# A change to a kernel

A Trainium2 kernel in raw Bass. Each change is traced through the code before it is run; then its result is given, and at the end why.

## The inputs

From the reference program:

~~~python
kernel_name = 'mk_decoder_postln_d2_seqx_r4_07c817'
~~~

The reference program's inputs, by name, type and shape:

~~~text
x: float32 [16, 256, 256]
ctx_1024: float32 [16, 256, 256]
L0_attn_wq: float32 [256, 64]
L0_attn_bq: float32 [64]
L0_attn_wqc: float32 [64, 128]
L0_attn_bqc: float32 [128]
L0_attn_wqr: float32 [256, 128]
L0_attn_bqr: float32 [128]
L0_attn_wkv: float32 [256, 64]
L0_attn_bkv: float32 [64]
L0_attn_wkr: float32 [256, 128]
L0_attn_bkr: float32 [128]
L0_attn_wkc: float32 [64, 128]
L0_attn_bkc: float32 [128]
L0_attn_wv: float32 [64, 256]
L0_attn_bv: float32 [256]
L0_attn_wo: float32 [256, 256]
L0_attn_bo: float32 [256]
L0_xattn_wq: float32 [256, 256]
L0_xattn_wk: float32 [256, 256]
L0_xattn_wv: float32 [256, 256]
L0_xattn_wo: float32 [256, 256]
L0_ffn_w_gate: float32 [1024, 256]
L0_ffn_w_up: float32 [1024, 256]
L0_ffn_w_down: float32 [256, 1024]
L1_attn_norm_scale: float32 [256]
L1_attn_in_w: float32 [512, 256]
L1_attn_in_b: float32 [512]
L1_attn_dw_w: float32 [256, 1, 3]
L1_attn_dw_b: float32 [256]
L1_attn_pw_w: float32 [256, 256]
L1_attn_pw_b: float32 [256]
L1_attn_f_win: float32 [64, 256]
L1_attn_f_wout: float32 [256, 64]
L1_attn_f_logA: float32 [64]
L1_attn_f_B: float32 [64]
L1_attn_f_C: float32 [64]
L1_attn_f_logdt: float32 []
L1_attn_b_win: float32 [64, 256]
L1_attn_b_wout: float32 [256, 64]
L1_attn_b_logA: float32 [64]
L1_attn_b_B: float32 [64]
L1_attn_b_C: float32 [64]
L1_attn_b_logdt: float32 []
L1_attn_out_w: float32 [256, 256]
L1_attn_out_b: float32 [256]
L1_xattn_W_q: float32 [256, 256]
L1_xattn_b_q: float32 [256]
L1_xattn_W_k: float32 [256, 256]
L1_xattn_b_k: float32 [256]
L1_xattn_W_v: float32 [256, 256]
L1_xattn_b_v: float32 [256]
L1_ffn_w1_w: float32 [1024, 256]
L1_ffn_w1_s: float32 [1024]
L1_ffn_w2_w: float32 [1024, 256]
L1_ffn_w2_s: float32 [1024]
L1_ffn_h1_w: float32 [1024, 1024]
L1_ffn_h1_s: float32 [1024]
L1_ffn_h2_w: float32 [1024, 1024]
L1_ffn_h2_s: float32 [1024]
L1_ffn_w3_w: float32 [256, 1024]
L1_ffn_w3_s: float32 [256]
~~~

## The kernel

This version passes the check below. Parts that the changes do not touch are left out, as marked.

~~~python
from contextlib import ExitStack
import numpy as np
import concourse.bass as bass
from concourse import mybir
P = 128
B, S, D = 16, 256, 256
TT = S // P
DT = D // P
H, HD = 16, 16
PAIRS = H // 2
SLOT = P // 2
QUAD = SLOT // HD
# ... lines 13 to 17 left out
INNER = 1024
IT = INNER // P
# ... lines 20 to 24 left out
ROUND = 1.5 * 2.0 ** 23
# ... lines 26 to 30 left out
AX = mybir.AxisListType
# ... lines 32 to 40 left out
        last = nc.tensor.matmul(out, l, r, start=start and n == 0, stop=stop and n == len(passes) - 1, **kw)
# ... lines 42 to 50 left out
def constants():
    ident = np.eye(P, dtype=np.float32)
# ... lines 53 to 65 left out
    return {
        "c_ones": ones.reshape(2 * H, PAIRS, 2, S),
        "c_ident": ident, "c_mask": mask, "c_rope": rope.astype(np.float32),
# ... lines 69 to 99 left out
def rstd_steps(nc, core, pool, mean_ready, rstd_ready, j, tiles, with_offset=False):
    pool.wait_ge(mean_ready, j + 1)
    nc.gpsimd.tensor_tensor(core.shifted[:, 0:tiles], core.moments[:, 0:tiles, 1], core.eps[:, 0:tiles], ALU.add)
# ... lines 103 to 105 left out
    last = nc.gpsimd.tensor_tensor(core.rstd[:, 0:tiles], core.shifted[:, 0:tiles], core.minus_half[:, 0:tiles], ALU.pow)
    if with_offset:
        pool.drain()
        last = nc.gpsimd.tensor_tensor(core.offset[:, 0:tiles], core.minus_mean[:, 0:tiles], core.rstd[:, 0:tiles], ALU.mult)
    last.then_inc(rstd_ready, 1)
def tile_of(core, i, t):
    return core.X[:, i, t * D:(t + 1) * D]
def piped_attention(nc, core, w, ctx_dram, first):
    tag = "latent" if first else "cross"
    ps, ident, ident16, masks = core.ps, core.ident, core.ident16, core.masks
# ... lines 116 to 119 left out
    with ExitStack() as mem:
        def sb(name, shape, dt=F32):
            return mem.enter_context(nc.sbuf_tensor(f"{tag}_{name}", shape, dt))
# ... lines 123 to 138 left out
        with ExitStack() as staging:
            def raw(name, shape):
                return staging.enter_context(nc.sbuf_tensor(f"{tag}_raw_{name}", shape, F32))
# ... lines 142 to 198 left out
        if not first:
            quant_raw, quant_sums, quant_total = sb("quant_raw", [P, 2, 2, INNER]), sb("quant_sums", [P, 3, 2]), sb("quant_total", [P, 3, 2 * P])
# ... lines 201 to 248 left out
        with nc.Block() as block:
            @block.sync
            def _(sp):
# ... lines 252 to 285 left out
                def load_sequence(b):
                    sp.dma_start(core.X[:, b, :].rearrange("p (t d) -> p t d", d=D), core.x_dram[b].rearrange("(t p) d -> p t d", p=P)).then_inc(core.x_in[b // 2], 16)
# ... lines 288 to 334 left out
            def _(pe):
# ... lines 336 to 374 left out
                def turn_maxima(i, half):
# ... lines 376 to 379 left out
                    for t in range(TT):
                        last = nc.tensor.transpose(ps[0:2 * 8, SECOND_RING + n % 2, t * P:(t + 1) * P], f32(max_parts[:, half, t].rearrange("p n h -> p (n h)")), ident[:])
# ... lines 382 to 398 left out
                def turn_state(i):
# ... lines 400 to 409 left out
                    for c in range(DT):
                        for t in range(TT):
                            last = nc.tensor.transpose(halved(M1)[:, c, t * P:(t + 1) * P], core.X[:, i, t * D + c * P:t * D + (c + 1) * P], ident[:])
# ... lines 413 to 461 left out
                def turn_out(i, t):
# ... lines 463 to 468 left out
                    for g in range(QUADS):
                        last = nc.tensor.transpose(quarters(M0)[:, g, :], mixed_raw[:, g, t * P:(t + 1) * P], ident[:])
                    last.then_inc(out_turned, 1)
                def turn_mixed(i):
                    pe.wait_ge(normed, TT * i + TT)
                    for c in range(DT):
                        for t in range(TT):
                            last = nc.tensor.transpose(halved(M0)[:, c, t * P:(t + 1) * P], mixed[:, t].rearrange("p h d -> p (h d)")[:, c * P:(c + 1) * P], ident[:])
# ... lines 477 to 536 left out
            def _(act):
# ... lines 538 to 601 left out
                def sum_matrix(m):
                    act.wait_ge(quant_in[m % 2], 16 * (m // 2) + 16)
                    for u in range(2):
                        nc.scalar.activation(core.quant_flat[m][:, u * INNER:(u + 1) * INNER], quant_raw[:, m % 2, u], ACT.Abs, accum_out=quant_sums[:, m, u:u + 1]).then_inc(quant_summed, 1)
# ... lines 606 to 670 left out
            def _(pool):
# ... lines 672 to 679 left out
                def row_statistics(i):
                    tiles = slice(TT * (i % 2), TT * (i % 2 + 1))
                    pool.wait_ge(mean_ready, i + 1)
                    nc.gpsimd.tensor_tensor(core.shifted[:, tiles], core.moments[:, tiles, 1], core.eps[:, tiles], ALU.add)
# ... lines 684 to 687 left out
                    nc.gpsimd.tensor_tensor(core.offset[:, tiles], core.minus_mean[:, tiles], core.rstd[:, tiles], ALU.mult).then_inc(rstd_ready, 1)
                def signs_of(m):
                    pool.wait_ge(quant_scaled, m + 1)
                    for u in range(2):
                        half = quant_raw[:, m % 2, u]
                        nc.gpsimd.tensor_scalar(half, half, core.quant_inv[:, m:m + 1], ROUND, ALU.mult, ALU.add)
                        pool.drain()
                        nc.gpsimd.tensor_scalar(half, half, ROUND + 1.0, ROUND - 1.0, ALU.min, ALU.max)
                        pool.drain()
                        last = nc.gpsimd.tensor_scalar(core.quant_flat[m][:, u * INNER:(u + 1) * INNER], half, -ROUND, 1.0, ALU.add, ALU.mult)
# ... lines 698 to 711 left out
                def rotate(i):
# ... lines 713 to 716 left out
                    nc.gpsimd.tensor_tensor(roped, biased, rope[:, 0:1, :].to_broadcast([P, 2, S]), ALU.mult)
                    nc.gpsimd.tensor_tensor(turned_by[:], turned_by[:], rope[:, 1:2, :].to_broadcast([P, 2, S]), ALU.mult)
                    pool.drain()
                    nc.gpsimd.tensor_tensor(roped, roped, turned_by[:], ALU.add).then_inc(roped_ready, 1)
                def add_bias(i):
                    pool.wait_ge(xT_raw, i + 1)
                    rows = core.X[:, i, :].rearrange("p (t d) -> p t d", d=D)
                    nc.gpsimd.tensor_tensor(rows, rows, b_out[:].to_broadcast([P, TT, D]), ALU.add).then_inc(x_biased, 1)
# ... lines 725 to 743 left out
            def _(dve):
                def maxima(i, g, step):
# ... lines 746 to 753 left out
                    nc.vector.tensor_reduce(out, scores, AX.X, ALU.max, negate=True).then_inc(max_taken, 1)
# ... lines 755 to 792 left out
                def add_rows(i):
# ... lines 794 to 797 left out
                    nc.vector.tensor_add(core.rows[:, tiles], halved(M0), core.X[:, i, :].rearrange("p (t d) -> p t d", d=D)).then_inc(rows_added, 1)
# ... lines 799 to 810 left out
                def compare_piece(u):
# ... lines 812 to 815 left out
                    nc.vector.scalar_tensor_tensor(raw, raw, 1.0, f32(rounded[:]), ALU.mult, ALU.not_equal, accum_out=core.differing[:, BASE + u:BASE + u + 1]).then_inc(piece_compared, 1)
                def scale_of_matrix(m):
                    dve.wait_ge(total_in, 16 * m + 16)
                    nc.vector.tensor_reduce(quant_mean[:, m:m + 1], quant_total[:, m, :], AX.X, ALU.add)
                    dve.drain()
                    nc.vector.tensor_scalar(core.quant_scale[:, m:m + 1], quant_mean[:, m:m + 1], 1.0 / (D * INNER), 1e-5, ALU.mult, ALU.max)
                    dve.drain()
                    nc.vector.reciprocal(core.quant_inv[:, m:m + 1], core.quant_scale[:, m:m + 1]).then_inc(quant_scaled, 1)
                def largest_of_state(i):
                    dve.wait_ge(normalized, i + 1)
                    nc.vector.tensor_reduce(core.x_max[:, i], core.X[:, i, :].rearrange("p (t d) -> p t d", d=D), AX.X, ALU.max, apply_absolute_value=True)
                for s in SLOTS:
                    if first and s == 1 - DEEP:
                        clear_rest()
                        dve.drain()
                    if first and s == -2:
                        dve.wait_ge(biases_in, BIASES)
                    if live(s + 1):
                        maxima(s + 1, 0, "A")
                    if live(s - 2):
                        add_rows(s - 2)
                    if live(s + 1):
                        maxima(s + 1, 0, "B")
                    if live(s + 2):
                        copy_values(s + 2)
                    if live(s + 1):
                        maxima(s + 1, 0, "C")
                    if first and live(s + 3):
                        heads_lo(s + 3)
                    if live(s + 1):
                        maxima(s + 1, 1, "A")
                    if live(s + DEEP):
                        state_lo(s + DEEP)
                    if live(s + 1):
                        maxima(s + 1, 1, "B")
                    if live(s - 1):
                        normalize_out(s - 1, 0)
                    if live(s + 1):
                        maxima(s + 1, 1, "C")
                        split_maxima(s + 1, 0)
                        maxima(s + 1, 2, "A")
                    if live(s - 1):
                        normalize_out(s - 1, 1)
                    compare_piece(piece_of(s, 0))
                    if live(s + 1):
                        maxima(s + 1, 2, "B")
                    if not first and live(s - 3):
                        largest_of_state(s - 3)
                    if not first and live(s + 3):
                        projected_lo(s + 3, 0, q_hi)
                    if matrix_at(s, 4) is not None:
                        scale_of_matrix(matrix_at(s, 4))
                    if live(s + 1):
                        maxima(s + 1, 2, "C")
                        maxima(s + 1, 3, "A")
                    if live(s - 1):
                        mixed_lo(s - 1)
                    compare_piece(piece_of(s, 1))
                    if live(s + 1):
                        maxima(s + 1, 3, "B")
                    if first and live(s + 5):
                        exchange(s + 5)
                    if not first and live(s + 3):
                        projected_lo(s + 3, 1, k_hi)
                    if live(s + 1):
                        maxima(s + 1, 3, "C")
                        split_maxima(s + 1, 1)
                    compare_piece(piece_of(s, 2))
def quantized_feed_forward(nc, core):
    ps = core.ps
    gate_w, up_w, down_w = core.quant_w
    w_scale = core.quant_scale
    TILES = B * TT
    with ExitStack() as mem:
        def sb(name, shape, dt=F32):
            return mem.enter_context(nc.sbuf_tensor(f"quant_{name}", shape, dt))
        def sem(name):
            return core.semaphore(f"quant_{name}")
# ... lines 894 to 900 stand in the diff
        x_measured, x_rounded, x_turned, xT_ready, in_scaled = (sem(n) for n in ("x_measured", "x_rounded", "x_turned", "xT_ready", "in_scaled"))
        gate_raw, up_raw, gated, hidden_ready, h_measured, h_rounded = (sem(n) for n in ("gate_raw", "up_raw", "gated", "hidden_ready", "h_measured", "h_rounded"))
        h_turned, hT_ready, down_raw, row_added = (sem(n) for n in ("h_turned", "hT_ready", "down_raw", "row_added"))
        mean_ready, rstd_ready, normalized = (sem(n) for n in ("mean_ready", "rstd_ready", "normalized"))
        GATE_BANK, UP_BANK, HT_BANK, XT_BANK, Y_BANK = 0, 2, 4, 6, 7
        def wide(b):
            return ps[:, b:b + 2, :].rearrange("p b n -> p (b n)")
        def turned_state():
            return ps[:, XT_BANK, :].rearrange("p (c s) -> p c s", s=S)
        with nc.Block() as block:
            @block.sync
            def _(sp):
                for dst, src in core.ssm_loads:
                    sp.dma_start(dst, src).then_inc(core.ssm_in, 16)
                for dst, src in core.to_stage:
                    sp.dma_start(dst, src).then_inc(core.weights_staged, 16)
            @block.tensor
            def _(pe):
                def turn_state(i):
                    pe.wait_ge(x_rounded, i + 1)
                    for c in range(DT):
                        for t in range(TT):
                            last = nc.tensor.transpose(turned_state()[:, c, t * P:(t + 1) * P], x_round[:, t, c * P:(c + 1) * P], core.ident[:])
                    last.then_inc(x_turned, 1)
                def expand(n, e, t, wt, base, done, freed):
                    if n >= 1:
                        pe.wait_ge(freed, n)
                    for half in range(2):
                        for c in range(DT):
                            last = nc.tensor.matmul(ps[:, base + half, :], x_qT[:, e, c, t * P:(t + 1) * P], wt[:, c, half * BANK:(half + 1) * BANK], start=c == 0, stop=c == DT - 1)
                    last.then_inc(done, 1)
                def gate_products(n, e, t):
                    expand(n, e, t, gate_w, GATE_BANK, gate_raw, gated)
                def up_products(n, e, t):
                    expand(n, e, t, up_w, UP_BANK, up_raw, hidden_ready)
# ... lines 936 to 942 stand in the diff
                    for c in range(IT):
                        last = nc.tensor.matmul(ps[:, Y_BANK, 0:D], h_qT[:, t, c, :], down_w[:, c, :], start=c == 0, stop=c == IT - 1)
                    last.then_inc(down_raw, 1)
                def pair_steps(j, last_pair):
                    for e in range(2):
                        for t in range(TT):
                            n, more = 2 * TT * j + TT * e + t, not (last_pair and e == 1)
                            if more:
# ... lines 951 to 959 stand in the diff
                                turn_state(2 * j + e + 2)
                turn_state(0)
                pe.wait_ge(xT_ready, 1)
                gate_products(0, 0, 0)
                up_products(0, 0, 0)
                turn_state(1)
                gate_products(1, 0, 1)
                up_products(1, 0, 1)
                for j in range(STEPS):
                    pair_steps(j, j == STEPS - 1)
            @block.scalar
            def _(act):
                def integers_of_state(i, e):
                    act.wait_ge(x_turned, i + 1)
                    nc.scalar.activation(x_qT[:, e], turned_state(), ACT.Copy, bias=-ROUND).then_inc(xT_ready, 1)
                def gate_tile(n, e, t, i):
                    if t == 0:
                        act.wait_ge(in_scaled, i + 1)
                    act.wait_ge(gate_raw, n + 1)
                    nc.scalar.activation(gate[:, t, :], wide(GATE_BANK), ACT.Silu, scale=in_scale[:, e, 0, t:t + 1]).then_inc(gated, 1)
                def integers_of_hidden(n, t):
                    act.wait_ge(h_turned, n + 1)
                    nc.scalar.activation(h_qT[:, t].rearrange("p c s -> p (c s)"), wide(HT_BANK), ACT.Copy, bias=-ROUND).then_inc(hT_ready, 1)
                def normalize(i, e):
                    act.wait_ge(rstd_ready, i + 1)
                    for t in range(TT):
                        n = TT * e + t
                        nc.scalar.activation(tile_of(core, i, t), core.rows[:, n, :], ACT.Identity, scale=core.rstd[:, n:n + 1], bias=core.offset[:, n:n + 1])
                integers_of_state(0, 0)
                gate_tile(0, 0, 0, 0)
                integers_of_state(1, 1)
                gate_tile(1, 0, 1, 0)
                for n in range(TILES):
                    i, t = divmod(n, TT)
                    if n + 2 < TILES:
                        gate_tile(n + 2, 1 - i % 2, t, i + 1)
                    integers_of_hidden(n, t)
                    if t == 0 and i + 2 < B:
                        integers_of_state(i + 2, i % 2)
                    if t == 0 and i >= 1:
                        normalize(i - 1, 1 - i % 2)
                normalize(B - 1, 1)
            @block.gpsimd
            def _(pool):
                def round_state(i, e, free):
                    pool.wait_ge(x_measured, 1 if i < B - 1 else 2)
                    if free is not None:
                        pool.wait_ge(x_turned, free)
                    for t in range(TT):
                        last = nc.gpsimd.tensor_scalar(x_round[:, t, :], tile_of(core, i, t), core.x_inv[:, i, t:t + 1], ROUND, ALU.mult, ALU.add)
                    last.then_inc(x_rounded, 1)
                def scale_inputs(i, e):
                    for n in range(2):
                        last = nc.gpsimd.tensor_scalar(in_scale[:, e, n], core.x_scale[:, i], w_scale[:, n:n + 1], None, ALU.mult)
                    last.then_inc(in_scaled, 1)
                def row_statistics(i, e):
                    tiles = slice(TT * e, TT * (e + 1))
                    pool.wait_ge(mean_ready, i + 1)
                    nc.gpsimd.tensor_tensor(core.shifted[:, tiles], core.moments[:, tiles, 1], core.eps[:, tiles], ALU.add)
                    nc.gpsimd.tensor_tensor(core.minus_mean[:, tiles], core.zeros[:, tiles], core.moments[:, tiles, 0], ALU.subtract)
                    pool.drain()
                    nc.gpsimd.tensor_tensor(core.rstd[:, tiles], core.shifted[:, tiles], core.minus_half[:, tiles], ALU.pow)
                    pool.drain()
# ... lines 1023 to 1029 stand in the diff
                def pair_steps(j, last_pair):
                    for e in range(2):
                        i = 2 * j + e
                        if not last_pair:
                            round_state(i + 2, e, i + 2)
                        round_hidden(TT * i + 1, 1)
                        if not last_pair:
                            scale_inputs(i + 2, e)
                        if not (last_pair and e == 1):
                            round_hidden(TT * i + 2, 0)
                        row_statistics(i, e)
                round_state(0, 0, None)
                scale_inputs(0, 0)
                round_state(1, 1, 1)
                scale_inputs(1, 1)
                round_hidden(0, 0)
                for j in range(STEPS):
                    pair_steps(j, j == STEPS - 1)
            @block.vector
            def _(dve):
                def scale_states(which):
                    nc.vector.tensor_scalar(core.x_scale[:, which], core.x_max[:, which], 1e-5, 1.0 / 127.0, ALU.max, ALU.mult)
                    dve.drain()
                    nc.vector.reciprocal(core.x_inv[:, which], core.x_scale[:, which]).then_inc(x_measured, 1)
# ... lines 1054 to 1064 stand in the diff
                    nc.vector.reciprocal(h_inv[:, one], h_scale[:, one]).then_inc(h_measured, 1)
                def add_row(n, i, e, t):
                    dve.wait_ge(down_raw, n + 1)
                    dve.wait_ge(out_scaled, n + 1)
                    nc.vector.scalar_tensor_tensor(core.rows[:, TT * e + t, :], ps[:, Y_BANK, 0:D], out_scale[:, t:t + 1],
                                                   tile_of(core, i, t), ALU.mult, ALU.add).then_inc(row_added, 1)
                def moments(i, e):
                    tiles = range(TT * e, TT * (e + 1))
                    dve.drain()
                    for n in tiles:
                        nc.vector.bn_stats(core.stats[:, n, :], core.rows[:, n, :])
                    dve.drain()
                    for n in tiles:
                        last = nc.vector.bn_aggr(core.moments[:, n, :], core.stats[:, n, :])
                    last.then_inc(mean_ready, 1)
                def finish_row(n):
                    i, t = divmod(n, TT)
                    add_row(n, i, i % 2, t)
                    if t == TT - 1:
                        moments(i, i % 2)
                nc.vector.memset(first_row[:], 0.0).then_inc(row_added, 1)
                scale_states(slice(0, B - 1))
                nc.vector.tensor_reduce(core.x_max[:, B - 1], core.X[:, B - 1, :].rearrange("p (t d) -> p t d", d=D), AX.X, ALU.max, apply_absolute_value=True)
                dve.drain()
                scale_states(slice(B - 1, B))
                dve.wait_ge(in_scaled, 1)
                for n in range(TILES):
                    i, t = divmod(n, TT)
                    if t == 0:
                        dve.wait_ge(in_scaled, i + 1)
# ... lines 1095 to 1101 stand in the diff
    ps = core.ps
    RMS_EPS, SMALL_A = 1e-6, 1e-6
    TAPS = 3
    ALL = slice(None)
    half = (slice(0, STATES), slice(STATES, P))
    with ExitStack() as mem:
        def sb(name, shape, dt=F32):
            return mem.enter_context(nc.sbuf_tensor(f"ssm_{name}", shape, dt))
        def sem(name):
            return core.semaphore(f"ssm_{name}")
        def pair(name, shape):
            return sb(name + "_hi", shape, F32R), sb(name + "_lo", shape, F32R)
        raw = core.ssm_raw
        norm_scale, in_b, dw_w, dw_b, pw_b, out_b = (raw[n] for n in ("norm_scale", "in_b", "dw_w", "dw_b", "pw_b", "out_b"))
        log_a, b_in, c_out, log_dt = (raw[n] for n in ("log_a", "b_in", "c_out", "log_dt"))
        gate_w, out_w, wout, taps_w = pair("gate_w", [P, DT, D]), pair("out_w", [P, DT, D]), pair("wout", [P, D]), pair("taps_w", [P, DT, TAPS, P])
        dt, neg_a, a_dt, decay, small, usual, denom, frac, drive, bias = (sb(n, [P, 1]) for n in (
            "dt", "neg_a", "a_dt", "decay", "small", "usual", "denom", "frac", "drive", "bias"))
        edges, constant_parts = sb("edges", [P, 2]), sb("constant_parts", [P, 1 + TAPS])
        with ExitStack() as folding:
            def fold_pair(name, shape):
                return tuple(folding.enter_context(nc.sbuf_tensor(f"ssm_{name}_{n}", shape, F32R)) for n in ("hi", "lo"))
            inner_w, pw_w, win, mixed_w = fold_pair("inner_w", [P, DT, D]), fold_pair("pw_w", [P, DT, D]), fold_pair("win", [P, DT, P]), fold_pair("mixed_w", [P, DT, TAPS, P])
            mixed_f = folding.enter_context(nc.sbuf_tensor("ssm_mixed_f", [P, DT, P], F32))
            params_exp, decay_in, decay_exp, drive_ready = (sem(n) for n in ("params_exp", "decay_in", "decay_exp", "drive_ready"))
            hi_done, lo_done, mixed_raw, mixed_hi, mixed_copied, mixed_ready, folded, folded_hi, constants_raw = (sem(n) for n in (
                "hi_done", "lo_done", "mixed_raw", "mixed_hi", "mixed_copied", "mixed_ready", "folded", "folded_hi", "constants_raw"))
            MIXED_BANK, FOLD_BANK, CONST_BANK = 0, 1, 3
            plain = [(raw["pw_w"][:], pw_w), (raw["win"][:], win), (raw["in_w"][:, :, 0:D], inner_w), (raw["out_w"][:], out_w)]
            with nc.Block() as block:
                @block.tensor
                def _(pe):
                    pe.wait_ge(lo_done, 2)
                    for m in range(DT):
                        for c in range(DT):
                            last = product(nc, ps[:, MIXED_BANK, m * P:(m + 1) * P], halves(pw_w, ALL, c, slice(m * P, (m + 1) * P)), halves(win, ALL, c), c == 0, c == DT - 1, skip_group_check=True)
                    last.then_inc(mixed_raw, 1)
                    pe.wait_ge(lo_done, 3)
                    pe.wait_ge(mixed_ready, 1)
                    for q in range(DT):
                        for m in range(DT):
                            last = product(nc, ps[:, FOLD_BANK + q, 0:TAPS * P], halves(inner_w, ALL, m, slice(q * P, (q + 1) * P)), halves(mixed_w, ALL, m), m == 0, m == DT - 1)
                        last.then_inc(folded, 1)
                    pe.wait_ge(mixed_copied, 1)
                    for n, (left, right) in enumerate([(raw["win"][:, c, :], pw_b[:, c:c + 1]) for c in range(DT)] + [(mixed_f[:, m, :], dw_b[:, m:m + 1]) for m in range(DT)]):
                        nc.tensor.matmul(ps[:, CONST_BANK, 0:1], left, right, start=n == 0, stop=n == 2 * DT - 1, skip_group_check=True)
                    for tap in range(TAPS):
                        for m in range(DT):
                            for n in range(2):
                                last = nc.tensor.matmul(ps[:, CONST_BANK, 1 + tap:2 + tap], f32(mixed_w[n][:, m, tap, :]), in_b[:, m:m + 1], start=m == 0 and n == 0, stop=m == DT - 1 and n == 1, skip_group_check=True)
                    last.then_inc(constants_raw, 1)
                @block.scalar
                def _(act):
                    act.wait_ge(core.ssm_in, core.SSM_IN)
                    for src, (hi, _) in plain[0:3]:
                        nc.scalar.copy(hi[:], src).then_inc(hi_done, 1)
                    nc.scalar.activation(dt[:], log_dt[:], ACT.Exp)
                    nc.scalar.activation(neg_a[:], log_a[:], ACT.Exp).then_inc(params_exp, 1)
                    act.wait_ge(mixed_raw, 1)
                    for m in range(DT):
                        for tap in range(TAPS):
                            last = nc.scalar.activation(mixed_w[0][:, m, tap, :], ps[:, MIXED_BANK, m * P:(m + 1) * P], ACT.Copy, scale=dw_w[:, m, tap:tap + 1])
                    last.then_inc(mixed_hi, 1)
                    nc.scalar.copy(mixed_f[:].rearrange("p c n -> p (c n)"), ps[:, MIXED_BANK, 0:DT * P]).then_inc(mixed_copied, 1)
                    act.wait_ge(decay_in, 1)
                    nc.scalar.activation(decay[:], a_dt[:], ACT.Exp, scale=-1.0).then_inc(decay_exp, 1)
                    for src, (hi, _) in plain[3:]:
                        nc.scalar.copy(hi[:], src).then_inc(hi_done, 1)
                    for c in range(DT):
                        nc.scalar.activation(gate_w[0][:, c], raw["in_w"][:, c, D:2 * D], ACT.Copy, scale=norm_scale[:, c:c + 1])
                    nc.scalar.activation(wout[0][:], raw["wout"][:], ACT.Copy, scale=c_out[:]).then_inc(hi_done, 1)
                    for q in range(DT):
                        act.wait_ge(folded, q + 1)
                        nc.scalar.activation(taps_w[0][:, q].rearrange("p a n -> p (a n)"), ps[:, FOLD_BANK + q, 0:TAPS * P], ACT.Copy, scale=norm_scale[:, q:q + 1]).then_inc(folded_hi, 1)
                @block.vector
                def _(dve):
# ... lines 1178 to 1187 left out
                    nc.vector.tensor_scalar(usual[:], small[:], -1.0, 1.0, ALU.mult, ALU.add)
                    dve.drain()
                    nc.vector.scalar_tensor_tensor(denom[:], neg_a[:], -1.0, usual[:], ALU.mult, ALU.mult)
# ... lines 1191 to 1197 left out
                    for m in range(DT):
                        for tap in range(TAPS):
                            last = nc.vector.scalar_tensor_tensor(mixed_w[1][:, m, tap, :], ps[:, MIXED_BANK, m * P:(m + 1) * P], dw_w[:, m, tap:tap + 1], f32(mixed_w[0][:, m, tap, :]), ALU.mult, ALU.subtract)
                    last.then_inc(mixed_ready, 1)
                    dve.wait_ge(decay_exp, 1)
                    nc.vector.scalar_tensor_tensor(frac[:], decay[:], -1.0, denom[:], ALU.add, ALU.mult)
                    nc.vector.tensor_mul(small[:], small[:], dt[:])
                    dve.drain()
                    nc.vector.scalar_tensor_tensor(frac[:], frac[:], usual[:], small[:], ALU.mult, ALU.add)
# ... lines 1207 to 1211 left out
                    for c in range(DT):
                        nc.vector.scalar_tensor_tensor(gate_w[1][:, c], raw["in_w"][:, c, D:2 * D], norm_scale[:, c:c + 1], f32(gate_w[0][:, c]), ALU.mult, ALU.subtract)
                    nc.vector.scalar_tensor_tensor(wout[1][:], raw["wout"][:], c_out[:], f32(wout[0][:]), ALU.mult, ALU.subtract)
                    for q in range(DT):
                        dve.wait_ge(folded_hi, q + 1)
                        nc.vector.scalar_tensor_tensor(taps_w[1][:, q].rearrange("p a n -> p (a n)"), ps[:, FOLD_BANK + q, 0:TAPS * P], norm_scale[:, q:q + 1], f32(taps_w[0][:, q]).rearrange("p a n -> p (a n)"), ALU.mult, ALU.subtract)
# ... lines 1218 to 1220 left out
                    nc.vector.tensor_reduce(bias[:], constant_parts[:], AX.X, ALU.add)
                    nc.vector.tensor_scalar(edges[:], constant_parts[:, 1:1 + TAPS:TAPS - 1], drive[:], -1.0, ALU.mult, ALU.mult)
# ... lines 1223 to 1230 left out
        gate, gated = paired(sb, "gate", [P, DT, S]), paired(sb, "gated", [P, DT, S])
# ... lines 1232 to 1237 left out
        XT_BANK, Z_BANK, U_BANK, Y_BANK, O_BANK = 0, 1, 3, 5, 7
# ... lines 1239 to 1245 left out
        def state(i):
            return core.X[:, i, :].rearrange("p (t d) -> p t d", d=D)
        with nc.Block() as block:
            @block.tensor
            def _(pe):
                def turn_state(i):
# ... lines 1252 to 1254 left out
                    for c in range(DT):
                        for t in range(TT):
                            last = nc.tensor.transpose(halved(XT_BANK)[:, c, t * P:(t + 1) * P], normed[:, TT * (i % 2) + t, c * P:(c + 1) * P], core.ident[:])
# ... lines 1258 to 1300 left out
            def _(act):
# ... lines 1302 to 1320 left out
                def gate_inner(i):
# ... lines 1322 to 1324 left out
                    for c in range(DT):
                        last = nc.scalar.activation(gate[i % 2][:, c], halved(Z_BANK + i % 2)[:, c, :], ACT.Sigmoid, bias=in_b[:, DT + c:DT + c + 1])
# ... lines 1327 to 1358 left out
            def _(pool):
                def add_half_bias(i):
                    pool.drain()
                    nc.gpsimd.tensor_tensor(state(i), state(i), half_b[:].to_broadcast([P, TT, D]), ALU.add).then_inc(based, 1)
                def correct_edges(i):
                    pool.wait_ge(u_driven, i + 1)
                    ends = driven[i % 2][:, 0:S:S - 1]
                    nc.gpsimd.tensor_tensor(ends, ends, edges[:], ALU.add).then_inc(driven_ready, 1)
                def row_statistics(i):
                    pool.wait_ge(mean_ready, i + 1)
                    nc.gpsimd.tensor_tensor(core.shifted[:, tiles(i)], core.moments[:, tiles(i), 1], core.eps[:, tiles(i)], ALU.add)
# ... lines 1370 to 1373 left out
                    nc.gpsimd.tensor_tensor(core.offset[:, tiles(i)], core.minus_mean[:, tiles(i)], core.rstd[:, tiles(i)], ALU.mult).then_inc(rstd_ready, 1)
                def normalize_state(i):
                    pool.wait_ge(squared, i + 1)
                    nc.gpsimd.tensor_tensor(ms[:, tiles(i)], square_sum[:, tiles(i)], ms_eps[:, tiles(i)], ALU.add)
# ... lines 1378 to 1382 left out
                    for n in range(TT * (i % 2), TT * (i % 2 + 1)):
                        last = nc.gpsimd.tensor_scalar(normed[:, n, :], tile_of(core, i, n % TT), inv_rms[:, n:n + 1], D ** 0.5, ALU.mult, ALU.mult)
                    last.then_inc(x_normed, 1)
                nc.gpsimd.memset(ms_eps[:], D * RMS_EPS)
                nc.gpsimd.tensor_scalar(half_b[:], out_b[:], 0.5, None, ALU.mult)
# ... lines 1388 to 1398 left out
            def _(dve):
                def add_rows(i):
# ... lines 1401 to 1404 left out
                    nc.vector.scalar_tensor_tensor(core.rows[:, tiles(i)], state(i), 2.0, halved(O_BANK), ALU.mult, ALU.add).then_inc(rows_added, 1)
# ... lines 1406 to 1412 left out
                def gate_outputs(i):
# ... lines 1414 to 1417 left out
                    nc.vector.tensor_mul(gated[i % 2][:], halved(Y_BANK + i % 2), gate[i % 2][:]).then_inc(gated_done, 1)
                def scan_states(i):
# ... lines 1420 to 1422 left out
                    for n, order in enumerate((slice(None), slice(None, None, -1))):
                        last = nc.vector.tensor_tensor_scan(states[i % 2][half[n], order], decay[half[n]].to_broadcast([STATES, S]), driven[i % 2][half[n], order], 0.0, ALU.mult, ALU.add)
# ... lines 1425 to 1451 left out
def full_attention(nc, core, w, ctx_dram):
# ... lines 1453 to 1455 left out
    with ExitStack() as mem:
        def sb(name, shape, dt=F32):
            return mem.enter_context(nc.sbuf_tensor(f"full_{name}", shape, dt))
# ... lines 1459 to 1478 left out
        XT_BANK, K_BANK, Q_BANK, V_BANK, S_BANK, P_BANK, O_BANK, VERDICT_BANK = range(8)
# ... lines 1480 to 1486 left out
        with nc.Block() as block:
            @block.sync
            def _(sp):
                sp.wait_ge(core.weights_staged, 16 * len(core.to_stage))
                for i in range(2, B + 5):
# ... lines 1492 to 1496 left out
                    if i >= 5:
                        sp.wait_ge(normalized, i - 4)
                        sp.dma_start(core.x_mid[(i - 5) // 2][:, (i - 5) % 2 * TT * D:((i - 5) % 2 + 1) * TT * D], core.X[:, i - 5, :]).then_inc(core.x_stored, 16)
                    if i == 6:
                        sp.dma_start(core.x_plus[:].rearrange("p t d -> p (t d)"), core.X[:, 0:2, :].rearrange("p b n -> p (b n)")).then_inc(core.x_first, 16)
            @block.tensor
            def _(pe):
# ... lines 1504 to 1510 left out
                def turn_state(i):
                    if i >= 1:
                        pe.wait_ge(xT_ready, i)
                    for c in range(DT):
                        for t in range(TT):
                            last = nc.tensor.transpose(halved(XT_BANK)[:, c, t * P:(t + 1) * P], core.X[:, i, t * D + c * P:t * D + (c + 1) * P], core.ident[:])
# ... lines 1517 to 1543 left out
                def turn_probs(i):
# ... lines 1545 to 1547 left out
                    for kt in range(TT):
                        for t in range(TT):
                            last = nc.tensor.transpose(halved(P_BANK)[:, kt, t * P:(t + 1) * P], probs[i % 2][:, t, kt * P:(kt + 1) * P], core.ident[:])
# ... lines 1551 to 1628 left out
            def _(pool):
# ... lines 1630 to 1636 left out
                def add_bias(i):
                    pool.wait_ge(xT_raw, i + 1)
                    rows = core.X[:, i, :].rearrange("p (t d) -> p t d", d=D)
                    nc.gpsimd.tensor_tensor(rows, rows, b_v[:].to_broadcast([P, TT, D]), ALU.add).then_inc(x_biased, 1)
                def row_statistics(i):
                    pool.wait_ge(mean_ready, i + 1)
                    nc.gpsimd.tensor_tensor(core.shifted[:, tiles(i)], core.moments[:, tiles(i), 1], core.eps[:, tiles(i)], ALU.add)
# ... lines 1644 to 1647 left out
                    nc.gpsimd.tensor_tensor(core.offset[:, tiles(i)], core.minus_mean[:, tiles(i)], core.rstd[:, tiles(i)], ALU.mult).then_inc(rstd_ready, 1)
# ... lines 1649 to 1657 left out
            def _(dve):
                def maxima(i):
# ... lines 1660 to 1662 left out
                    nc.vector.tensor_reduce(neg_max[i % 2][:], halved(S_BANK), AX.X, ALU.max, negate=True)
                    dve.drain()
                    nc.vector.tensor_scalar(bias[i % 2][:], neg_max[i % 2][:], scale, None, ALU.mult).then_inc(bias_ready, 1)
# ... lines 1666 to 1668 left out
                def split_projected(i, hi, b, dst, column, done):
                    dve.wait_ge(hi, i + 1)
                    for m in range(DT):
                        last = nc.vector.scalar_tensor_tensor(dst[i % 2][1][:, m], halved(b)[:, m, :], column[:, m:m + 1], f32(dst[i % 2][0][:, m]), ALU.add, ALU.subtract)
# ... lines 1673 to 1680 left out
                def add_rows(i):
# ... lines 1682 to 1686 left out
                    for t in range(TT):
                        last = nc.vector.scalar_tensor_tensor(core.rows[:, TT * (i % 2) + t, :], halved(O_BANK)[:, t, :], inv_sum[i % 2][:, t:t + 1], tile_of(core, i, t), ALU.mult, ALU.add)
# ... lines 1689 to 1698 left out
                nc.vector.tensor_reduce(core.count[:], ps[0:1, VERDICT_BANK, 0:PIECES], AX.X, ALU.add)
# ... lines 1700 to 1716 left out
def feed_forward(nc, core, w, out):
    ps, ident = core.ps, core.ident
# ... lines 1719 to 1721 left out
    with ExitStack() as mem:
        def sb(name, shape, dt=F32):
            return mem.enter_context(nc.sbuf_tensor(f"ffn_{name}", shape, dt))
# ... lines 1725 to 1730 left out
        h2, w3 = sb("h2", [P, IT, INNER], F32R), sb("w3", [P, IT, D], F32R)
# ... lines 1732 to 1735 left out
        gate = core.x_now[:].rearrange("p (a t) d -> p a (t d)", a=2)
# ... lines 1737 to 1745 left out
        GATE_BANK, UP_BANK, HIDDEN_BANK, XT_BANK, Y_BANK = 0, 2, 0, 4, 6
# ... lines 1747 to 1754 left out
        with nc.Block() as block:
# ... lines 1756 to 1784 left out
            def _(pe):
                def turn_state(i):
# ... lines 1787 to 1791 left out
                    for c in range(DT):
                        for t in range(TILES):
                            last = nc.tensor.transpose(ps[:, XT_BANK + c, t * P:(t + 1) * P], x_in[:, t, c * P:(c + 1) * P], ident[:])
# ... lines 1795 to 1802 left out
                def gate_and_up(general, i):
                    pe.wait_ge(xT_ready, i + 1)
                    for m in range(IT):
                        for tile, base, done, freed, chunk in ((w1, GATE_BANK, gate_raw, gated, 4), (w2, UP_BANK, up_raw, u_ready, 6)):
# ... lines 1807 to 1879 left out
            def _(act):
# ... lines 1881 to 1883 left out
                def gate_chunk(i, m):
# ... lines 1885 to 1887 left out
                    nc.scalar.activation(gate[:, m % 2], ps[:, GATE_BANK + m % 2, :], ACT.Silu, scale=s1[:, m:m + 1]).then_inc(gated, 1)
# ... lines 1889 to 1926 left out
            def _(dve):
# ... lines 1928 to 1930 left out
                def u_chunk(i, m):
# ... lines 1932 to 1936 left out
                    nc.vector.scalar_tensor_tensor(u_slots[:, m % 2], ps[:, UP_BANK + m % 2, :], s2[:, m:m + 1], gate[:, m % 2], ALU.mult, ALU.mult).then_inc(u_ready, 1)
# ... lines 1938 to 1969 left out
                def normalize(j):
                    dve.wait_ge(rstd_ready, j + 1)
                    for t in range(TILES):
                        last = nc.vector.tensor_scalar(rows[:, t, :], rows[:, t, :], core.moments[:, t, 0:1], core.rstd[:, t:t + 1], ALU.subtract, ALU.mult)
# ... lines 1974 to 1996 left out
def decoder(nc, a, out):
    with ExitStack() as sems, ExitStack() as mem:
        core = Core()
        core.nc, core.stage_semaphores = nc, []
        core.ps = mem.enter_context(nc.psum_tensor("ps", [P, 8, BANK], F32))
        def small(name, shape, dt=F32):
            return mem.enter_context(nc.sbuf_tensor(name, shape, dt))
        core.ident, core.ident16 = small("ident", [P, P]), small("ident16", [P, P], BF16)
        core.x_now, core.x_plus, core.rows = (small(n, [P, CHAINS * TT, D]) for n in ("x_now", "x_plus", "rows"))
        core.stats, core.moments = small("stats", [P, CHAINS * TT, 6]), small("moments", [P, CHAINS * TT, 2])
        core.shifted, core.rstd, core.minus_half, core.eps, core.minus_mean, core.offset, core.zeros = (small(n, [P, CHAINS * TT]) for n in (
            "shifted", "rstd", "minus_half", "eps", "minus_mean", "offset", "zeros"))
        core.differing = small("differing", [P, PIECES])
        core.ones, core.count, core.inexact = small("ones", [P, 1]), small("count", [1, 1]), small("inexact", [1, 1], mybir.dt.int32)
        core.x_max, core.x_scale, core.x_inv = (small(n, [P, B, TT]) for n in ("x_max", "x_scale", "x_inv"))
        core.quant_scale, core.quant_inv, core.margin = (small(n, [P, w]) for n, w in (("quant_scale", 3), ("quant_inv", 3), ("margin", 16)))
        state_mem = mem.enter_context(ExitStack())
        core.X = state_mem.enter_context(nc.sbuf_tensor("state", [P, B, TT * D], F32))
        attention_mem = state_mem.enter_context(ExitStack())
        core.masks = attention_mem.enter_context(nc.sbuf_tensor("masks", [P, 2, 4, P], BF16))
        mask_f = core.rows[:, 0, :].rearrange("p (n k) -> p n k", n=2)
        core.x_in = [sems.enter_context(nc.semaphore(f"x_in{n}")) for n in range(B // 2)]
        core.x_dram = a["x"]
        core.early_in = sems.enter_context(nc.semaphore("early_in"))
        core.x_stored = sems.enter_context(nc.semaphore("x_stored"))
        core.x_first = sems.enter_context(nc.semaphore("x_first"))
        core.x_mid = nc.dram_tensor("x_mid", [B // 2, P, 2 * TT * D], F32, kind="Internal").ap()
        core.weights_staged = sems.enter_context(nc.semaphore("weights_staged"))
        core.staged, core.to_stage, core.pieces = {}, [], []
# ... lines 2026 to 2032 left out
        with nc.Block() as block:
            @block.sync
            def _(sp):
                sp.dma_start(core.ident[:], a["c_ident"]).then_inc(const_in, 16)
                sp.dma_start(mask_f[:, 0, :], a["c_mask"][0]).then_inc(const_in, 16)
                sp.dma_start(mask_f[:, 1, :], a["c_mask"][1]).then_inc(const_in, 16)
                for b in range(2):
                    sp.dma_start(core.X[:, b, :].rearrange("p (t d) -> p t d", d=D), a["x"][b].rearrange("(t p) d -> p t d", p=P)).then_inc(core.x_in[0], 16)
            @block.vector
            def _(dve):
# ... lines 2043 to 2046 left out
                nc.vector.tensor_copy(core.ident16[:], core.ident[:])
# ... lines 2048 to 2050 left out
        core.quant_w = [quant_mem.enter_context(nc.sbuf_tensor(n, shape, BF16, side="right")) for n, shape in (
            ("quant_gate_w", [P, DT, INNER]), ("quant_up_w", [P, DT, INNER]), ("quant_down_w", [P, IT, D]))]
        core.quant_flat = [t[:].rearrange("p c n -> p (c n)") for t in core.quant_w]
        core.quant_source = [a["L0_ffn_" + n] for n in ("w_gate", "w_up", "w_down")]
# ... lines 2055 to 2064 left out
        core.ssm_in = sems.enter_context(nc.semaphore("ssm_in"))
        ssm_mem = state_mem.enter_context(ExitStack())
        core.ssm_raw = {n: ssm_mem.enter_context(nc.sbuf_tensor("ssm_raw_" + n, shape, F32)) for n, shape in (
            ("pw_w", [P, DT, D]), ("win", [P, DT, P]), ("in_w", [P, DT, 2 * D]), ("wout", [P, D]), ("out_w", [P, DT, D]), ("out_b", [P, 1, D]),
            ("norm_scale", [P, DT]), ("in_b", [P, 2 * DT]), ("dw_w", [P, DT, 3]), ("dw_b", [P, DT]), ("pw_b", [P, DT]),
            ("log_a", [P, 1]), ("b_in", [P, 1]), ("c_out", [P, 1]), ("log_dt", [P, 1]))}
        core.ssm_loads = [(core.ssm_raw[n][:], a["L1_attn_" + n]) for n in ("pw_w", "in_w", "out_w", "norm_scale", "in_b", "dw_w", "dw_b", "pw_b")]
# ... lines 2072 to 2077 left out
        core.SSM_IN = 16 * len(core.ssm_loads)
# ... lines 2079 to 2081 left out
        mem.enter_context(nc.sbuf_tensor("right_margin", [P, 120], F32, side="right"))
        core.w1, core.w2 = (mem.enter_context(nc.sbuf_tensor(n, [P, DT, INNER], F32R, side="right")) for n in ("w1", "w2"))
        core.h1 = mem.enter_context(nc.sbuf_tensor("h1", [P, IT, INNER], F32R, side="right"))
        core.early = [(tile[:, c, :], core.staged[name][:, c, :]) for tile, name, count in ((core.w1, "w1_w", DT), (core.w2, "w2_w", DT), (core.h1, "h1_w", IT)) for c in range(count)]
# ... lines 2086 to 2152 left out
~~~

## The check

Each version is built for the chip and then run in the instruction-level simulator with its race detector on. The run must end, and the outputs must be finite and agree with the reference within bounds. A version can fail by a data race, a semaphore race, a deadlock, NaN or inf, wrong values, a read of memory that it has not written, or a refusal by the build. The simulator fills memory that was never written with NaN and refuses most reads of bytes that still belong to an earlier tile.

## Change 1, to the kernel above

~~~diff
--- before.py
+++ after.py
@@ -894,7 +894,7 @@
         first_row = sb("first_row", [P, 1])
         x_round, x_qT = sb("x_round", [P, TT, D]), sb("x_qT", [P, 2, DT, S], BF16)
         in_scale = sb("in_scale", [P, 2, 2, TT])
-        gate, hidden = sb("gate", [P, 2, INNER]), sb("hidden", [P, 2, INNER])
+        gate, hidden = sb("gate", [P, 2, INNER]), sb("hidden", [P, 4, INNER])
         h_qT = sb("h_qT", [P, 2, IT, P], BF16)
         h_max, h_scale, h_inv, out_scale = (sb(n, [P, 2]) for n in ("h_max", "h_scale", "h_inv", "out_scale"))
         out_scaled = sem("out_scaled")
@@ -936,7 +936,7 @@
                 def turn_hidden(n, t):
                     pe.wait_ge(h_rounded, n + 1)
                     for c in range(IT):
-                        last = nc.tensor.transpose(wide(HT_BANK)[:, c * P:(c + 1) * P], hidden[:, t, c * P:(c + 1) * P], core.ident[:])
+                        last = nc.tensor.transpose(wide(HT_BANK)[:, c * P:(c + 1) * P], hidden[:, n % 4, c * P:(c + 1) * P], core.ident[:])
                     last.then_inc(h_turned, 1)
                 def down_products(n, t):
                     pe.wait_ge(hT_ready, n + 1)
@@ -951,9 +951,8 @@
                                 if t == 0:
                                     pe.wait_ge(xT_ready, 2 * j + e + 2)
                                 gate_products(n + 2, 1 - e, t)
+                                up_products(n + 2, 1 - e, t)
                             turn_hidden(n, t)
-                            if more:
-                                up_products(n + 2, 1 - e, t)
                             pe.wait_ge(row_added, n + 1)
                             down_products(n, t)
                             if t == 0 and not last_pair:
@@ -1023,7 +1022,7 @@
                     nc.gpsimd.tensor_tensor(core.offset[:, tiles], core.minus_mean[:, tiles], core.rstd[:, tiles], ALU.mult).then_inc(rstd_ready, 1)
                 def round_hidden(n, t):
                     pool.wait_ge(h_measured, n + 1)
-                    nc.gpsimd.tensor_scalar(hidden[:, t, :], hidden[:, t, :], h_inv[:, t:t + 1], ROUND, ALU.mult, ALU.add).then_inc(h_rounded, 1)
+                    nc.gpsimd.tensor_scalar(hidden[:, n % 4, :], hidden[:, n % 4, :], h_inv[:, t:t + 1], ROUND, ALU.mult, ALU.add).then_inc(h_rounded, 1)
                     if n >= 2:
                         pool.wait_ge(row_added, n)
                     nc.gpsimd.tensor_scalar(out_scale[:, t:t + 1], h_scale[:, t:t + 1], w_scale[:, 2:3], None, ALU.mult).then_inc(out_scaled, 1)
@@ -1054,11 +1053,11 @@
                 def hidden_product(n, e, t):
                     dve.wait_ge(gated, n + 1)
                     dve.wait_ge(up_raw, n + 1)
-                    nc.vector.scalar_tensor_tensor(hidden[:, t, :], wide(UP_BANK), in_scale[:, e, 1, t:t + 1], gate[:, t, :], ALU.mult, ALU.mult).then_inc(hidden_ready, 1)
-                def measure_hidden(t):
+                    nc.vector.scalar_tensor_tensor(hidden[:, n % 4, :], wide(UP_BANK), in_scale[:, e, 1, t:t + 1], gate[:, t, :], ALU.mult, ALU.mult).then_inc(hidden_ready, 1)
+                def measure_hidden(n, t):
                     one = slice(t, t + 1)
                     dve.drain()
-                    nc.vector.tensor_reduce(h_max[:, one], hidden[:, t, :], AX.X, ALU.max, apply_absolute_value=True)
+                    nc.vector.tensor_reduce(h_max[:, one], hidden[:, n % 4, :], AX.X, ALU.max, apply_absolute_value=True)
                     dve.drain()
                     nc.vector.tensor_scalar(h_scale[:, one], h_max[:, one], 1e-5, 1.0 / 127.0, ALU.max, ALU.mult)
                     dve.drain()
@@ -1095,7 +1094,7 @@
                     hidden_product(n, i % 2, t)
                     if n >= 2:
                         finish_row(n - 2)
-                    measure_hidden(t)
+                    measure_hidden(n, t)
                 for n in (TILES - 2, TILES - 1):
                     finish_row(n)
 def state_space(nc, core):
~~~

### Trace

1. The diff, in order.
 - `hidden` grows from `[P, 2, INNER]` to `[P, 4, INNER]` fp32.
 - `turn_hidden` reads slot `n % 4` instead of `t`.
 - In PE `pair_steps`, `up_products(n + 2, ...)` moves ahead of `turn_hidden(n)`. This touches banks 2-3, `up_raw` and `hidden_ready`.
 - `round_hidden` reads and writes slot `n % 4`, in place.
 - `hidden_product` writes slot `n % 4`. `measure_hidden` gains `n` and reduces slot `n % 4`, and its call is updated.

2. Shape and space. The added bytes are 2*1024*4 = 8 KiB per partition. Printed tiles alive in this phase:
 - `state` 32 KiB; `x_now`, `x_plus` and `rows` about 12 KiB with four tiles each; quant weights 12 KiB; the `ssm_raw` tiles about 11 KiB.
 - If already allocated, `w1`, `w2`, `h1` and the margin add 48.5 KiB.
 - The phase's own tiles are now 2 + 2 + 8 + 16 + 4 = 32 KiB.
 
 That is near 150 KiB against about 208 KiB usable, as the Trainium skill's SBUF page gives it. Some allocations are left out, so the exact total cannot be formed, but the printed margin is large.

3. Do all users of a tile agree on the slot? `hidden_product(n)`, `measure_hidden(n)`, `round_hidden(n)` and `turn_hidden(n)` each use `n % 4` with a global `n`. Pool calls are `round_hidden(0, 0)`, `(TT * i + 1, 1)` and `(TT * i + 2, 0)`, so n = 0, 1, 2, 3, ... up to 31 and slots 0, 1, 2, 3, 0, ... . The h_* columns stay on `t = n % 2` everywhere. No slot is read before its `hidden_product`: h_measured n+1 guards the rounding and h_rounded n+1 guards the transposes.

4. PE order by hand. Prologue: gate(0), up(0), gate(1), up(1). Step 0: gate(2), up(2), turn(0), down(0), turn_state(2). Step 1: gate(3), up(3), turn(1), down(1). Step 2: gate(4), up(4), turn(2), down(2), turn_state(3). Steps 30 and 31 have `more` false: only turn and down.

5. Can `hidden_product(4)` overwrite slot 0 before turn(0) has read it? It waits `up_raw >= 5`, which comes from up(4) in step 2, after turn(0) and turn(1) on PE. The skill's TensorE page says matmuls start and complete in program order, and a transpose is one of them. In general up(n+4) is in step n+2, after turn(n). Last: hidden_product(31) uses slot 3; up(31) is in step 29 and turn(27) was in step 27. The in-place rounding of n precedes turn(n) through h_rounded. Both the read and the rewrite are closed.

6. Previously up(n+2) after turn(n) also implied that round_hidden(n) had finished. Who relied on it? `h_max`, `h_scale` and `h_inv` still have two columns.
 - measure_hidden(n+2) rewrites column t. On DVE, iteration n+2 is hidden_product(n+2), finish_row(n), measure_hidden(n+2).
 - finish_row(n) waits `down_raw >= n + 1`, which chains to hT_ready, h_turned, h_rounded n+1: the `h_inv` read is over.
 - It also waits `out_scaled >= n + 1`, from the instruction that reads `h_scale`.
 
 With n = 0: measure_hidden(2) follows add_row(0), which waited for both. The lost implication is replaced by waits already there.

7. Is `out_scale[:, t]` rewritten early? round_hidden(n) waits `row_added >= n`; with the memset's one increment, that means add_row(n-2) is done, the last reader of that column. Unchanged.

8. Is `gate[:, t]` overwritten before hidden_product(n) reads it? gate_tile(n+2) waits `gate_raw >= n + 3`. gate(n+2) on PE follows up(n+1), which waited `hidden_ready >= n + 1`, so hidden_product(n) is done. For n = 0: up(1) waits hidden_ready 1, then gate(2). The move leaves up(n+1) ahead of gate(n+2).

9. PSUM banks. up(n+2) writes banks 2-3 after `hidden_ready >= n + 2`, so hidden_product(n+1) has read them. HT banks 4-5: turn(n+1) follows down(n), which waited hT_ready n+1. Bank 7: down(n) waits row_added n+1, which is add_row(n-1). Each bank keeps its guard.

10. Deadlock: up(n+2) now blocks turn(n). Does hidden_product(n+1) need turn(n)?
 - Before it on DVE: finish_row(n-2), which needs down(n-2), and measure_hidden(n). PE at step n has issued down(n-1).
 - Its own waits: up_raw n+2, from up(n+1) in step n-1, and gated n+2, from gate_tile(n+1) in ACT iteration n-1, ahead of integers_of_hidden(n-1). Neither needs turn(n).
 
 For n = 0: hidden_product(1) needs gate(1), up(1) and measure_hidden(0); all are free.

11. Odd n adds in_scaled. Take n = 5: up(7) waits hidden_product(6), which waits `in_scaled >= 4`, that is scale_inputs(3).
 - On Pool that is in the pair step of i = 1: round_state(3) waits x_turned 3, from turn_state(2) in PE step 0; round_hidden(3) waits h_measured 4 and row_added 3, that is add_row(1), from DVE iteration 3.
 - row_statistics(0) before it waits mean_ready 1, from finish_row(1), also iteration 3.
 - gate_tile(6) runs at the head of ACT iteration 4, needing integers_of_hidden(3) before it, fed by turn(3) in step 3. normalize(1) comes after gate_tile(6) in that iteration.
 
 Nothing there waits for turn(5). Step 29's up(31) waits hidden_product(30), with in_scaled 16 from scale_inputs(15) in Pool's i = 13 step, which is earlier still.

12. Then turn(n) waits round_hidden(n). At n = 4 Pool has passed scale_inputs(3) and needs h_measured 5, from DVE iteration 4 after finish_row(2), which needs down(2). down(4) waits add_row(3), in iteration 5 after hidden_product(5), whose up(5) is in step 3. This progresses.

13. `x_qT[:, e]`: integers_of_state(i+2) waits turn_state(i+2), in step 2i; up(2i+1) is already in step 2i-1. `in_scale[:, e]`: scale_inputs(i+2) follows round_hidden(2i+1), whose h_measured wait covers hidden_product(2i+1), and through it gated. `h_qT[:, t]`: turn(n+2) follows down(n). All hold.

14. Semaphores keep one incrementing engine each and the same counts; up_raw still reaches 32. Operands keep fp32 SBUF for the Pool op and the transposes, with one PSUM input in `hidden_product`.

15. Nothing found stands as a fault. The riskiest new access is hidden_product(n+4) writing slot `n % 4`, closed by `dve.wait_ge(up_raw, n + 1)` with up(n+4) behind turn(n) in PE order; next is the two-column `h_inv`, closed by the waits in `add_row`. The forecast is that the change passes.

Verdict before the run: it passes the check (chance of passing: 94 in 100).

### Result

The version passed the check. It also gave the right result on a Trainium2 chip.

## Why change 1 passed

A near version failed with a data race:

~~~text
RaceCondition: Single-core race (core 0)
WRITE(quant_hidden) without proper synchronization with prior op READ(quant_hidden) which is PE instruction #5441, but this WRITE is only synchronized with PE instructions through #5440.
Prior Instruction I-12923 :  PE Matmult wait:S[quant_h_rounded]>=1 out=[dt.float32@ps_set+2048:[[4096, 128], [1, 128]]] in=[dt.float32@ident_set:[[128, 128], [1, 128]], dt.float32@quant_hidden_set:[[2048, 128], [1, 128]]] start_tensor_calc=True stop_tensor_calc=True is_transpose=True tile_size=(128, 128) tile_position=(0, 0) 
[cut]
~~~

From that version to this one (the hunks that bear on the fault; one other is left out):

~~~diff
--- before.py
+++ after.py
@@ -895,5 +895,5 @@
         x_round, x_qT = sb("x_round", [P, TT, D]), sb("x_qT", [P, 2, DT, S], BF16)
         in_scale = sb("in_scale", [P, 2, 2, TT])
-        gate, hidden = sb("gate", [P, 2, INNER]), sb("hidden", [P, 2, INNER])
+        gate, hidden = sb("gate", [P, 2, INNER]), sb("hidden", [P, 4, INNER])
         h_qT = sb("h_qT", [P, 2, IT, P], BF16)
         h_max, h_scale, h_inv, out_scale = (sb(n, [P, 2]) for n in ("h_max", "h_scale", "h_inv", "out_scale"))
@@ -937,5 +937,5 @@
                     pe.wait_ge(h_rounded, n + 1)
                     for c in range(IT):
-                        last = nc.tensor.transpose(wide(HT_BANK)[:, c * P:(c + 1) * P], hidden[:, t, c * P:(c + 1) * P], core.ident[:])
+                        last = nc.tensor.transpose(wide(HT_BANK)[:, c * P:(c + 1) * P], hidden[:, n % 4, c * P:(c + 1) * P], core.ident[:])
                     last.then_inc(h_turned, 1)
                 def down_products(n, t):
@@ -1023,5 +1023,5 @@
                 def round_hidden(n, t):
                     pool.wait_ge(h_measured, n + 1)
-                    nc.gpsimd.tensor_scalar(hidden[:, t, :], hidden[:, t, :], h_inv[:, t:t + 1], ROUND, ALU.mult, ALU.add).then_inc(h_rounded, 1)
+                    nc.gpsimd.tensor_scalar(hidden[:, n % 4, :], hidden[:, n % 4, :], h_inv[:, t:t + 1], ROUND, ALU.mult, ALU.add).then_inc(h_rounded, 1)
                     if n >= 2:
                         pool.wait_ge(row_added, n)
@@ -1054,9 +1054,9 @@
                     dve.wait_ge(gated, n + 1)
                     dve.wait_ge(up_raw, n + 1)
-                    nc.vector.scalar_tensor_tensor(hidden[:, t, :], wide(UP_BANK), in_scale[:, e, 1, t:t + 1], gate[:, t, :], ALU.mult, ALU.mult).then_inc(hidden_ready, 1)
-                def measure_hidden(t):
+                    nc.vector.scalar_tensor_tensor(hidden[:, n % 4, :], wide(UP_BANK), in_scale[:, e, 1, t:t + 1], gate[:, t, :], ALU.mult, ALU.mult).then_inc(hidden_ready, 1)
+                def measure_hidden(n, t):
                     one = slice(t, t + 1)
                     dve.drain()
-                    nc.vector.tensor_reduce(h_max[:, one], hidden[:, t, :], AX.X, ALU.max, apply_absolute_value=True)
+                    nc.vector.tensor_reduce(h_max[:, one], hidden[:, n % 4, :], AX.X, ALU.max, apply_absolute_value=True)
                     dve.drain()
                     nc.vector.tensor_scalar(h_scale[:, one], h_max[:, one], 1e-5, 1.0 / 127.0, ALU.max, ALU.mult)
~~~

The risk lies in moving `up_products(n + 2, 1 - e, t)` ahead of `turn_hidden(n, t)`. `hidden_product` waits for `gated` and `up_raw`, and nothing in it waits for `h_turned`. Before the change, `up_raw >= n + 3` also meant that the transposes of tile n were over, since they came first on PE. That protected two slots.

The near version has the moved call and a two-slot `hidden`. Its message names a READ by PE instruction #5441, a transpose with `wait:S[quant_h_rounded]>=1`, so `turn_hidden(0, 0)`. Its output is at `ps_set+2048`, which is bank 4, and its input row is 2048 elements, two slots of 1024. The WRITE is ordered only through #5440. The writer's call is not named; likely it is `hidden_product(2, ...)`, waiting for `up_raw >= 3`.

Here the write goes to `hidden[:, n % 4, :]`. Tile n's slot is next written by product n+4, behind up(n+4), which PE issues in step n+2, after the transposes of step n. The Trainium skill's TensorE page states that matmuls start and complete in program order. The deciding rule, from the code and that page, is that the PE product awaited before a slot's rewrite must follow the slot's last transpose, unless another wait covers those transposes. The simulator and the chip run both passed.

The trace in hindsight. The forecast was right. Step 5 decided it: up(n+4) stands in step n+2, after turn(n), down to tile 31 with up(31) in step 29 and turn(27) in step 27. Step 6 closed the second risk: `h_max`, `h_scale` and `h_inv` keep two columns, and the `down_raw` and `out_scaled` waits in `add_row` guard their rewrite. Steps 10 to 12 closed the deadlock question. Step 2 assumed four tiles in `x_now`, `x_plus` and `rows` and left some allocations unsummed; the build's acceptance settles the space doubt.

To carry over. When a producer's matmul is moved ahead of the transposes that read a shared buffer, recheck every writer that used that matmul's semaphore as proof the transposes were over. Count whether the added slots put the next rewrite behind a matmul issued after those reads, and check the small per-slot scalars that did not grow.
